# A change to a kernel

A Trainium2 kernel in Tile. Each change is traced through the code before it is run; then its result is given, and at the end why.

## The inputs

From the reference program:

~~~python
kernel_name = 'mk_cond_resid_d2_seqx_r2_4a87ed'
_drawn_inputs = setup_inputs
def setup_inputs(seed: int=0):
    np.random.seed(seed)
    _w = jnp.asarray
    def _rec_inputs():
        import jax
        import jax.numpy as jnp
        _rk = jax.random.key(seed)
        x = -0.000125 + 0.9999 * jax.random.normal(jax.random.fold_in(_rk, 1), (4, 1024, 512), jnp.float32)
        _lenS = 1024 - jax.random.randint(jax.random.fold_in(_rk, 7), (4,), 0, max(1, 1024 // 4) + 1, jnp.int32)
        _lenS2 = 1024 - jax.random.randint(jax.random.fold_in(_rk, 8), (4,), 0, max(1, 1024 // 4) + 1, jnp.int32)
        cond_1024 = 0.00513981 + 1.0024 * jax.random.normal(jax.random.fold_in(_rk, 11), (4, 512), jnp.float32)
        return (x, cond_1024)
    x, cond_1024 = _rec_inputs()
    def _L0_cond_setup():
        import jax, jax.numpy as jnp
        import numpy as np
        IN_FEATURES = 512
        OUT_FEATURES = 512
        BATCH = 32
        SEQ = 512
        EPS = 1e-08
        key = jax.random.key(seed)
        k1, k2, k3 = jax.random.split(key, 3)
        Efou = jax.random.normal(k1, (BATCH, SEQ, IN_FEATURES), dtype=jnp.float32)
        y = jax.random.normal(k2, (BATCH, IN_FEATURES), dtype=jnp.float32)
        weight = jax.random.normal(k3, (IN_FEATURES, OUT_FEATURES), dtype=jnp.float32)
        return {'Efou': Efou, 'y': y, 'weight': weight}
    _L0_cond_all = _L0_cond_setup()
    _L0_cond_in = {k: v for k, v in _L0_cond_all.items() if k in ('weight',)}
    del _L0_cond_all
    def _L1_cond_setup():
        import jax, jax.numpy as jnp
        import numpy as np
        D, HS, HE, E, K = (512, 1024, 512, 8, 2)
        B, T = (4, 512)
        N_SHARED = 1
        key = jax.random.key(seed)
        ks = jax.random.split(key, 9)
        g = lambda k, shape, s: jax.random.normal(k, shape, jnp.float32) * s
        return {'x': g(ks[0], (B, T, D), 1.0), 't_emb': g(ks[1], (B, D), 1.0), 'router_W': g(ks[2], (2 * D, E), 0.01), 'router_bias': jnp.zeros((E,), jnp.float32), 'w1': g(ks[3], (D, HS), 0.02), 'w3': g(ks[4], (D, HS), 0.02), 'w2': g(ks[5], (HS, D), 0.02), 'W1e': g(ks[6], (E, D, HE), 0.02), 'W2e': g(ks[7], (E, HE, D), 0.02)}
    _L1_cond_all = _L1_cond_setup()
    _L1_cond_in = {k: v for k, v in _L1_cond_all.items() if k in ('router_W', 'router_bias', 'w1', 'w3', 'w2', 'W1e', 'W2e')}
    del _L1_cond_all
    return {'x': x, 'cond_1024': cond_1024, 'L0_cond_weight': _L0_cond_in['weight'], 'L1_cond_router_W': _L1_cond_in['router_W'], 'L1_cond_router_bias': _L1_cond_in['router_bias'], 'L1_cond_w1': _L1_cond_in['w1'], 'L1_cond_w3': _L1_cond_in['w3'], 'L1_cond_w2': _L1_cond_in['w2'], 'L1_cond_W1e': _L1_cond_in['W1e'], 'L1_cond_W2e': _L1_cond_in['W2e']}
def setup_inputs(seed=0):
    import zlib
    import numpy as np
    out = dict(_drawn_inputs(seed))
    spreads = {'L1_cond_router_bias': (0.0, 0.769)}
    factors = {'L1_cond_router_W': 19.985}
    for name, (base, spread) in spreads.items():
        noise = np.random.default_rng([zlib.crc32(name.encode()), seed]).standard_normal(out[name].shape)
        drawn = base * np.exp(spread * noise) if base else spread * noise
        out[name] = jnp.asarray(drawn.astype(out[name].dtype))
    for name, factor in factors.items():
        out[name] = (out[name] * factor).astype(out[name].dtype)
    return out
~~~

## The kernel

This version passes the check below.

~~~python
import math
from contextlib import ExitStack
import concourse.bass as bass
import concourse.tile as tile
from concourse import mybir
from concourse._compat import with_exitstack
from concourse.bass import ds, ts
FP = mybir.dt.float32
I32 = mybir.dt.int32
U32 = mybir.dt.uint32
AF = mybir.ActivationFunctionType
ALU = mybir.AluOpType
AX = mybir.AxisListType
P = 128
Q = 32
TB = 512
GS = 256
EPS = 1e-8
DENOM_MIN = 1e-9
LOWEST = -3.0e38
TAIL = 2
WARM = 5
@with_exitstack
def kernel_body(
    ctx: ExitStack,
    tc: tile.TileContext,
    x: bass.AP,
    cond: bass.AP,
    w0: bass.AP,
    router_w: bass.AP,
    router_bias: bass.AP,
    w1: bass.AP,
    w3: bass.AP,
    w2: bass.AP,
    w1e: bass.AP,
    w2e: bass.AP,
    out: bass.AP,
):
    nc = tc.nc
    B, S, D = x.shape
    HS = w1.shape[1]
    E, _, HE = w1e.shape
    N = B * S
    KC = D // P
    NB = N // TB
    NS = TB // P
    NT = N // P
    BPB = S // TB
    HSC = HS // P
    HC = HE // P
    SUB = GS // P
    SEGS = GS // Q
    NSLOT = 2 * N // GS + E - 1
    ROWS = NSLOT * GS
    LINES = ROWS // Q
    scale = 1.0 / math.sqrt(D)
    third = 1.0 / 3.0
    early = NB - TAIL
    x_f = x.rearrange("b s d -> (b s) d")
    out_f = out.rearrange("b s d -> (b s) d")
    ctx.enter_context(tc.manual_schedule())
    const = ctx.enter_context(tc.tile_pool(name="const", bufs=1))
    big = ctx.enter_context(tc.tile_pool(name="big", bufs=early))
    keep = ctx.enter_context(tc.tile_pool(name="keep", bufs=TAIL))
    shw = ctx.enter_context(tc.tile_pool(name="shw", bufs=1))
    dram = ctx.enter_context(tc.tile_pool(name="dram", bufs=1, space=bass.MemoryType.DRAM))
    ps_a = ctx.enter_context(tc.tile_pool(name="ps_a", bufs=4, space=bass.MemoryType.PSUM))
    ps_b = ctx.enter_context(tc.tile_pool(name="ps_b", bufs=4, space=bass.MemoryType.PSUM))
    def bank_a(name):
        return ps_a.tile([P, TB], FP, tag="a", name=name)
    def bank_b(name):
        return ps_b.tile([P, TB], FP, tag="b", name=name)
    x1_d = dram.tile([N, D], FP, name="x1_d")
    ys_d = dram.tile([ROWS, D], FP, name="ys_d")
    base_d = dram.tile([early * TB, D], FP, name="base_d")
    tok_d = dram.tile([ROWS, 1], I32, name="tok_d")
    x1_segs = x1_d.rearrange("n (g c) -> (n g) c", c=P)
    def rows_to_features(eng, tile_ap, dram_2d):
        v = dram_2d.rearrange("(g k j) o -> g j k o", g=KC, k=KC, j=Q)
        for g in range(KC):
            eng.dma_start(out=tile_ap[ts(g, Q)], in_=v[g])
    def load_segments(eng, tile_ap, dram_rows):
        v = dram_rows.rearrange("(q i) (g c) -> g i q c", i=Q, c=P)
        for g in range(KC):
            eng.dma_start(out=tile_ap[ts(g, Q)], in_=v[g])
    def store_segments(eng, dram_rows, tile_ap):
        v = dram_rows.rearrange("(q i) (g c) -> g i q c", i=Q, c=P)
        for g in range(KC):
            eng.dma_start(out=v[g], in_=tile_ap[ts(g, Q)])
    idx = [const.tile([P, NT], I32, name=f"idx{i}") for i in range(2)]
    gate = [const.tile([P, NT], FP, name=f"gate{i}") for i in range(2)]
    owner = const.tile([1, NSLOT], I32, name="owner")
    toks = const.tile([P, LINES], I32, name="toks")
    bias_sb = const.tile([P, E], FP, name="bias_sb")
    score = const.tile([P, NT, E], FP, name="score")
    dmod = const.tile([P, KC * B], FP, name="dmod")
    t_logit = const.tile([P, B, E], FP, name="t_logit")
    w1_sb = shw.tile([P, KC, HS], FP, name="w1_sb")
    w3_sb = shw.tile([P, KC, HS], FP, name="w3_sb")
    w2_sb = shw.tile([P, HSC, D], FP, name="w2_sb")
    lin_ctx = ctx.enter_context(ExitStack())
    lin0 = lin_ctx.enter_context(tc.tile_pool(name="lin0", bufs=1))
    lseg = lin_ctx.enter_context(tc.tile_pool(name="lseg", bufs=3))
    lin = lin_ctx.enter_context(tc.tile_pool(name="lin", bufs=2))
    cond_sb = lin0.tile([B, D], FP, name="cond_sb")
    cond_p = lin0.tile([B, KC, P], FP, name="cond_p")
    ident4 = lin0.tile([B, B], FP, name="ident4")
    w0_sb = lin0.tile([P, KC, D], FP, name="w0_sb")
    condT = lin0.tile([P, KC, B], FP, name="condT")
    ysT = lin0.tile([P, KC, B], FP, name="ysT")
    ys2 = lin0.tile([P, KC, B], FP, name="ys2")
    var = lin0.tile([P, KC * B], FP, name="var")
    newt = lin0.tile([P, KC * B], FP, name="newt")
    prod = lin0.tile([P, KC, B, E], FP, name="prod")
    rw_sb = lin0.tile([P, KC, E], FP, name="rw_sb")
    segs, xTs, x1T = {}, {}, {}
    HALF = TB // 2
    def load_segments_part(eng, blk, lo, n):
        v = x_f[ds(blk * TB + lo, n)].rearrange("(q i) (g c) -> g i q c", i=Q, c=P)
        for g in range(KC):
            eng.dma_start(out=segs[blk][ts(g, Q), ds(lo // Q, n // Q)], in_=v[g])
    def load_x(eng, blk):
        segs[blk] = lseg.tile([P, TB // Q, P], FP, tag="seg", name=f"seg{blk}")
        load_segments_part(eng, blk, 0, TB)
    nc.gpsimd.dma_start(out=cond_sb, in_=cond)
    rows_to_features(nc.sync, w0_sb, w0)
    segs[0] = lseg.tile([P, TB // Q, P], FP, tag="seg", name="seg0")
    load_segments_part(nc.scalar, 0, 0, HALF)
    load_segments_part(nc.scalar, 0, HALF, HALF)
    idle = lin0.tile([P, TB], FP, name="idle")
    nc.vector.memset(idle, 0.0)
    pz = bank_b("pz")
    for _ in range(WARM):
        nc.tensor.matmul(pz, lhsT=idle[:, :P], rhs=idle, start=True, stop=True)
    nc.scalar.activation(newt, idle[:, : KC * B], AF.Square)
    nc.gpsimd.memset(ident4, 0.0)
    nc.gpsimd.affine_select(
        out=ident4, in_=ident4, compare_op=ALU.not_equal, fill=1.0, base=0, pattern=[[-1, B]], channel_multiplier=1
    )
    ones = const.tile([P, 2 * P], FP, name="ones")
    nc.gpsimd.memset(ones, 1.0)
    rows_to_features(nc.gpsimd, rw_sb, router_w[ds(D, D)])
    nc.gpsimd.dma_start(out=bias_sb, in_=router_bias.partition_broadcast(P))
    nc.vector.tensor_copy(
        cond_p.rearrange("b k (g j) -> b g k j", g=KC), cond_sb.rearrange("b (g k j) -> b g k j", g=KC, k=KC)
    )
    pc = bank_b("pc")
    for k in range(KC):
        nc.tensor.transpose(pc[:, ds(k * B, B)], cond_p[:, k], ident4)
    nc.vector.tensor_copy(condT, pc[:, : KC * B].rearrange("p (k b) -> p k b", b=B))
    nc.vector.tensor_scalar(ysT, condT, scale, None, ALU.mult)
    nc.vector.tensor_tensor(ys2, ysT, ysT, ALU.mult)
    before = const.tile([P, P], FP, name="before")
    nc.gpsimd.memset(before, 0.0)
    nc.gpsimd.affine_select(
        out=before, in_=before, compare_op=ALU.is_ge, fill=1.0, base=0, pattern=[[-1, P]], channel_multiplier=1
    )
    falling = const.tile([P, NT, E], FP, name="falling")
    for e in range(E):
        nc.gpsimd.memset(falling[:, :, e : e + 1], float(E - e))
    steps = const.tile([P, NSLOT], FP, name="steps")
    nc.gpsimd.iota(steps, pattern=[[1, NSLOT]], base=0, channel_multiplier=0, allow_small_or_imprecise_dtypes=True)
    token = const.tile([P, NT], I32, name="token")
    nc.gpsimd.iota(token, pattern=[[P, NT]], base=0, channel_multiplier=1)
    part = const.tile([P, 1], FP, name="part")
    for g in range(KC):
        nc.gpsimd.memset(part[ts(g, Q)], float(g))
    nc.gpsimd.memset(toks, 0)
    nc.gpsimd.dma_start(out=tok_d.rearrange("(p c) o -> p (c o)", p=P), in_=toks[:, : ROWS // P])
    def by_chunk(ap):
        return ap.rearrange("p (g k j) -> p k g j", g=KC, k=KC)
    def new_wm(b):
        return lin.tile([P, KC, KC, P], FP, tag="wm", name=f"wm{b}")
    def modulate(wm, b, k):
        nc.vector.tensor_scalar(
            wm[:, k].rearrange("p k (g j) -> p k g j", g=KC),
            by_chunk(w0_sb[:, k, :]),
            ysT[:, k, b : b + 1],
            None,
            ALU.mult,
        )
    def new_xT(blk):
        xTs[blk] = lin.tile([P, KC, TB], FP, tag="xT", name=f"xT{blk}")
    def turn_x(blk, k, lo=0, n=TB):
        nc.vector.transpose(xTs[blk][:, k, ds(lo, n)], segs[blk][:, ds(lo // Q, n // Q), ts(k, Q)])
    w0sq = keep.tile([P, KC, KC, P], FP, tag="keep", name="w0sq")
    wms = {0: new_wm(0)}
    new_xT(0)
    for k in range(KC):
        modulate(wms[0], 0, k)
        turn_x(0, k, 0, HALF)
        nc.scalar.activation(
            w0sq[:, k].rearrange("p k (g j) -> p k g j", g=KC), by_chunk(w0_sb[:, k, :]), AF.Square
        )
    for k in range(KC):
        turn_x(0, k, HALF, HALF)
    for k in range(KC):
        nc.vector.tensor_tensor(
            prod[:, k],
            condT[:, k, :].unsqueeze(2).to_broadcast([P, B, E]),
            rw_sb[:, k, :].unsqueeze(1).to_broadcast([P, B, E]),
            ALU.mult,
        )
    load_x(nc.scalar, 1)
    load_x(nc.scalar, 2)
    pd = bank_b("pd")
    def norm_product(i):
        oc, k = i // KC, i % KC
        nc.tensor.matmul(
            pd[:, ds(oc * B, B)], lhsT=w0sq[:, k, oc, :], rhs=ys2[:, k, :], start=(k == 0), stop=(k == KC - 1)
        )
    def norm():
        pt = bank_b("pt")
        for k in range(KC):
            nc.tensor.matmul(
                pt[:, : B * E],
                lhsT=ones[:, :P],
                rhs=prod[:, k].rearrange("p b e -> p (b e)"),
                start=(k == 0),
                stop=(k == KC - 1),
            )
        nc.vector.tensor_scalar(var, pd[:, : KC * B], EPS, None, ALU.add)
        nc.scalar.activation(newt, var, AF.Sqrt)
        nc.vector.reciprocal(dmod, newt)
        nc.vector.tensor_tensor(newt, dmod, dmod, ALU.mult)
        nc.vector.tensor_tensor(newt, newt, var, ALU.mult)
        nc.vector.tensor_scalar(newt, newt, -0.5, 1.5, ALU.mult, ALU.add)
        nc.vector.tensor_tensor(dmod, dmod, newt, ALU.mult)
        nc.vector.tensor_copy(t_logit, pt[:, : B * E].rearrange("p (b e) -> p b e", e=E))
    def residual(blk, oc, pa):
        b = blk // BPB
        nc.vector.scalar_tensor_tensor(
            x1T[blk][:, oc, :], pa, dmod[:, ds(oc * B + b, 1)], xTs[blk][:, oc, :], ALU.mult, ALU.add
        )
    def turn_back(blk, ks):
        if blk not in backs:
            backs[blk] = lin.tile([P, TB // Q, P], FP, tag="back", name=f"back{blk}")
        for k in ks:
            nc.vector.transpose(backs[blk][:, :, ts(k, Q)], x1T[blk][:, k, :])
        if ks[-1] == KC - 1:
            store_segments(nc.sync, x1_d[ts(blk, TB)], backs[blk])
    backs = {}
    for blk in range(NB):
        b = blk // BPB
        if blk >= early:
            x1T[blk] = keep.tile([P, KC, TB], FP, tag="keep", name=f"x1T{blk}")
        else:
            x1T[blk] = big.tile([P, KC, TB], FP, tag="big", name=f"x1T{blk}")
        bank = bank_b if blk % 2 else bank_a
        pas = [bank(f"pl{blk}_{oc}") for oc in range(KC)]
        def product(oc, k, lo=0, n=TB):
            nc.tensor.matmul(
                pas[oc][:, ds(lo, n)],
                lhsT=wms[b][:, k, oc, :],
                rhs=xTs[blk][:, k, ds(lo, n)],
                start=(k == 0),
                stop=(k == KC - 1),
            )
        if blk == 0:
            for k in range(KC):
                for oc in range(KC):
                    product(oc, k, 0, HALF)
            for k in range(KC):
                for oc in range(KC):
                    product(oc, k, HALF, HALF)
                    norm_product(k * KC + oc)
            new_xT(1)
            for k in range(KC):
                turn_x(1, k)
            norm()
        elif blk + 1 < NB:
            new_xT(blk + 1)
        if (blk + 1) % BPB == 0 and blk + 1 < NB:
            wms[b + 1] = new_wm(b + 1)
        for oc in range(KC):
            if blk > 0:
                for k in range(KC):
                    product(oc, k)
            if blk + 1 < NB:
                if blk > 0:
                    turn_x(blk + 1, oc)
                if (blk + 1) % BPB == 0:
                    modulate(wms[b + 1], b + 1, oc)
            residual(blk, oc, pas[oc])
            if blk > 0:
                turn_back(blk - 1, [oc])
        if 2 < blk + 2 < NB:
            load_x(nc.sync, blk + 2)
        if blk == 0:
            rows_to_features(nc.sync, w1_sb, w1)
        if blk == 1:
            rows_to_features(nc.sync, w3_sb, w3)
        if blk == 3:
            nc.sync.dma_start(out=w2_sb, in_=w2.rearrange("(k p) d -> p k d", p=P))
    def wide(v):
        return v.unsqueeze(2).to_broadcast([P, NT, E])
    later = {}
    rt_ctx = ctx.enter_context(ExitStack())
    def row_tile(name):
        return later["row"].tile([P, D], FP, tag="row", name=name)
    def open_pools():
        lin_ctx.close()
        for name, bufs in (("hpool", 3), ("tmp", 2), ("row", 18)):
            later[name] = ctx.enter_context(tc.tile_pool(name=name, bufs=bufs))
        rt = rt_ctx.enter_context(tc.tile_pool(name="rt", bufs=1))
        later["rw"] = rt.tile([P, D, E], FP, name="rw")
        nc.gpsimd.dma_start(
            out=later["rw"].rearrange("p f e -> p (f e)"),
            in_=router_w[:D].rearrange("f e -> (f e)").partition_broadcast(P),
        )
        later["waste"] = rt.tile([P, D], FP, name="waste")
        for name in ("sel", "hit", "one", "two"):
            later[name] = rt.tile([P, NT, E], FP, name=name)
        for name in ("picked", "run"):
            later[name] = rt.tile([P, E, NT], FP, name=name)
        for name in ("top", "den", "live", "half"):
            later[name] = rt.tile([P, NT], FP, name=name)
        for name in ("cnt", "shift", "ns", "upto"):
            later[name] = rt.tile([P, E], FP, name=name)
        later["last"] = rt.tile([P, E + 1], FP, name="last")
        later["full"] = rt.tile([P, E, N // GS], FP, name="full")
        later["edge"] = rt.tile([P, N // GS], FP, name="edge")
        later["own"] = rt.tile([P, NSLOT, E], FP, name="own")
        later["ownf"] = rt.tile([P, NSLOT], FP, name="ownf")
        later["high"] = rt.tile([P, NT], I32, name="high")
        later["low"] = rt.tile([P, NT], I32, name="low")
        later["addr"] = [rt.tile([P, NT], I32, name=f"addr{i}") for i in range(2)]
        later["toks_raw"] = rt.tile([P, LINES], I32, name="toks_raw")
    def score_tile(t):
        r = held.pop(t)
        for e in range(E):
            nc.vector.tensor_tensor_reduce(
                out=later["waste"],
                in0=r,
                in1=later["rw"][:, :, e],
                scale=1.0,
                scalar=t_logit[:, t // (S // P), e : e + 1],
                op0=ALU.mult,
                op1=ALU.add,
                accum_out=score[:, t, e : e + 1],
            )
    def sigmoid():
        nc.scalar.activation(score, score, AF.Sigmoid)
    def pick(onehot):
        sel, hit, top = later["sel"], later["hit"], later["top"]
        nc.vector.tensor_reduce(top, sel, AX.X, ALU.max)
        nc.vector.tensor_tensor(hit, sel, wide(top), ALU.is_equal)
        nc.vector.tensor_tensor(hit, hit, falling, ALU.mult)
        nc.vector.tensor_reduce(top, hit, AX.X, ALU.max)
        nc.vector.tensor_tensor(onehot, falling, wide(top), ALU.is_equal)
    def pick_first():
        nc.vector.tensor_tensor(later["sel"], score, bias_sb.unsqueeze(1).to_broadcast([P, NT, E]), ALU.add)
        pick(later["one"])
    def pick_second():
        one, two, sel = later["one"], later["two"], later["sel"]
        nc.vector.scalar_tensor_tensor(sel, one, LOWEST, sel, ALU.mult, ALU.add)
        pick(two)
    def count():
        one, two, picked, run, last, cnt = (later[n] for n in ("one", "two", "picked", "run", "last", "cnt"))
        nc.vector.tensor_tensor(picked.rearrange("p e t -> p t e"), one, two, ALU.add)
        nc.vector.tensor_tensor_scan(
            run.rearrange("p e t -> p (e t)"), ones, picked.rearrange("p e t -> p (e t)"), 0.0, ALU.mult, ALU.add
        )
        nc.vector.memset(last[:, 0:1], 0.0)
        nc.vector.tensor_copy(last[:, 1:].unsqueeze(2), run[:, :, NT - 1 : NT])
        nc.vector.tensor_tensor(cnt, last[:, 1:], last[:, :E], ALU.subtract)
    def across():
        pp = bank_a("pp")
        later["pp"] = pp
        nc.tensor.matmul(pp[:, :E], lhsT=before, rhs=later["cnt"], start=True, stop=True)
        nc.tensor.matmul(pp[:, ds(E, E)], lhsT=ones[:, :P], rhs=later["cnt"], start=True, stop=True)
    def slots_of_experts():
        pp, cnt, shift, last, edge, full, ns, upto, own, ownf = (
            later[n] for n in ("pp", "cnt", "shift", "last", "edge", "full", "ns", "upto", "own", "ownf")
        )
        nc.vector.tensor_tensor(shift, pp[:, :E], last[:, :E], ALU.subtract)
        nc.vector.tensor_copy(cnt, pp[:, ds(E, E)])
        nc.vector.tensor_scalar(edge, steps[:, : N // GS], float(GS), None, ALU.mult)
        nc.vector.tensor_tensor(
            full,
            cnt.unsqueeze(2).to_broadcast([P, E, N // GS]),
            edge.unsqueeze(1).to_broadcast([P, E, N // GS]),
            ALU.is_gt,
        )
        nc.vector.tensor_reduce(ns, full, AX.X, ALU.add)
        nc.vector.tensor_tensor_scan(upto, ones[:, :E], ns, 0.0, ALU.mult, ALU.add)
        nc.vector.tensor_tensor(
            own,
            steps.unsqueeze(2).to_broadcast([P, NSLOT, E]),
            upto.unsqueeze(1).to_broadcast([P, NSLOT, E]),
            ALU.is_ge,
        )
        nc.vector.tensor_reduce(ownf, own, AX.X, ALU.add)
        nc.vector.tensor_scalar(owner, ownf[0:1, :], float(E - 1), None, ALU.min)
    def positions():
        run, picked, shift, upto, ns, hit, top = (
            later[n] for n in ("run", "picked", "shift", "upto", "ns", "hit", "top")
        )
        nc.vector.tensor_tensor(upto, upto, ns, ALU.subtract)
        nc.vector.scalar_tensor_tensor(shift, upto, float(GS), shift, ALU.mult, ALU.add)
        nc.vector.tensor_tensor(run, run, picked, ALU.subtract)
        nc.vector.tensor_tensor(run, run, shift.unsqueeze(2).to_broadcast([P, E, NT]), ALU.add)
        for onehot, i in ((later["one"], 0), (later["two"], 1)):
            nc.vector.tensor_tensor(hit, onehot, run.rearrange("p e t -> p t e"), ALU.mult)
            nc.vector.tensor_reduce(top, hit, AX.X, ALU.add)
            nc.vector.tensor_copy(idx[i], top)
    def addresses():
        high, low = later["high"], later["low"]
        for i in range(2):
            nc.vector.tensor_scalar(high, idx[i], 5, None, ALU.arith_shift_right)
            nc.vector.tensor_scalar(low, idx[i], Q - 1, None, ALU.bitwise_and)
            nc.vector.scalar_tensor_tensor(later["addr"][i], low, float(LINES), high, ALU.mult, ALU.add)
    def gates():
        hit, den, live, top, half = (later[n] for n in ("hit", "den", "live", "top", "half"))
        for onehot, g in ((later["one"], gate[0]), (later["two"], gate[1])):
            nc.vector.tensor_tensor(hit, onehot, score, ALU.mult)
            nc.vector.tensor_reduce(g, hit, AX.X, ALU.add)
        nc.vector.tensor_tensor(den, gate[0], gate[1], ALU.add)
        nc.vector.tensor_scalar(live, den, DENOM_MIN, None, ALU.is_gt)
        nc.vector.tensor_scalar(den, den, DENOM_MIN, None, ALU.add)
        nc.vector.reciprocal(top, den)
        nc.vector.tensor_tensor(top, top, live, ALU.mult)
        nc.vector.tensor_scalar(half, live, -0.5, 0.5, ALU.mult, ALU.add)
        for g in gate:
            nc.vector.tensor_tensor(g, g, top, ALU.mult)
            nc.vector.tensor_tensor(g, g, half, ALU.add)
            nc.vector.tensor_scalar(g, g, third, None, ALU.mult)
    scatters = []
    def scatter(ts_):
        for t in ts_:
            for i in range(2):
                ins = nc.gpsimd.indirect_dma_start(
                    out=tok_d,
                    out_offset=bass.IndirectOffsetOnAxis(ap=later["addr"][i][:, t : t + 1].bitcast(U32), axis=0),
                    in_=token[:, t : t + 1],
                    in_offset=None,
                    bounds_check=ROWS - 1,
                )
                for other in scatters:
                    tc.declare_no_dep(ins.ins, other.ins, reason="positions are distinct")
                scatters.append(ins)
    def read_tokens():
        raw = later["toks_raw"]
        v = tok_d.rearrange("(i l) o -> i (l o)", i=Q)
        for g in range(KC):
            nc.sync.dma_start(out=raw[ts(g, Q)], in_=v)
    def segment_index():
        nc.vector.tensor_scalar(toks, later["toks_raw"], float(KC), part, ALU.mult, ALU.add)
    held = {}
    def fetch_row(t, rows_d):
        held[t] = row_tile(f"row{t}")
        nc.sync.dma_start(out=held[t], in_=rows_d[ts(t, P)])
    class Shared:
        py = {}
        def __init__(self, blk, hc):
            self.blk, self.hc = blk, hc
        def products(self):
            blk, hc = self.blk, self.hc
            if hc == 0:
                self.py[blk] = [bank_b(f"ps{blk}_{s}") for s in range(NS)]
            p1 = bank_a(f"p1_{blk}_{hc}")
            for k in range(KC):
                nc.tensor.matmul(
                    p1, lhsT=w1_sb[:, k, ts(hc, P)], rhs=x1T[blk][:, k, :], start=(k == 0), stop=(k == KC - 1)
                )
            p3 = bank_a(f"p3_{blk}_{hc}")
            for k in range(KC):
                nc.tensor.matmul(
                    p3, lhsT=w3_sb[:, k, ts(hc, P)], rhs=x1T[blk][:, k, :], start=(k == 0), stop=(k == KC - 1)
                )
            self.p1, self.p3 = p1, p3
        def activate(self):
            blk, hc = self.blk, self.hc
            act = later["tmp"].tile([P, TB], FP, tag="act", name=f"act{blk}_{hc}")
            nc.scalar.activation(act, self.p1, AF.Silu)
            self.h = later["hpool"].tile([P, TB], FP, tag="h", name=f"h{blk}_{hc}")
            nc.vector.tensor_tensor(self.h, act, self.p3, ALU.mult)
        def first(self):
            self.products()
            self.activate()
        def second(self):
            blk, hc = self.blk, self.hc
            for s in range(NS):
                nc.tensor.matmul(
                    self.py[blk][s],
                    lhsT=self.h[:, ts(s, P)],
                    rhs=w2_sb[:, hc, :],
                    start=(hc == 0),
                    stop=(hc == HSC - 1),
                )
            if blk < early and HSC - 1 > hc >= HSC - 1 - NS:
                fetch_row(blk * NS + hc - (HSC - 1 - NS), x1_d)
            if hc == HSC - 1:
                for s in range(NS):
                    t = blk * NS + s
                    r = held.pop(t)
                    nc.vector.scalar_tensor_tensor(r, self.py[blk][s], third, r, ALU.mult, ALU.add)
                    if blk < early:
                        nc.scalar.dma_start(out=base_d[ts(t, P)], in_=r)
                    else:
                        nc.sync.dma_start(out=out_f[ts(t, P)], in_=r)
    weights, rows, xg = {}, {}, {}
    def fetch_weights(j):
        ev = nc.values_load(owner[0:1, j : j + 1], engines=[mybir.EngineType.SP], min_val=0, max_val=E - 1)
        wa = big.tile([P, KC, HE], FP, tag="big", name=f"wa{j}")
        wb = big.tile([P, HC, D], FP, tag="big", name=f"wb{j}")
        va = w1e.rearrange("e (g k j) h -> e g j k h", g=KC, k=KC, j=Q)
        for g in range(KC):
            nc.sync.dma_start(out=wa[ts(g, Q)], in_=va[ds(ev, 1), g][0])
        nc.sync.dma_start(out=wb, in_=w2e.rearrange("e (k p) d -> e p k d", p=P)[ds(ev, 1)][0])
        weights[j] = (wa, wb)
    def gather_rows(j):
        seg = later["xseg"].tile([P, SEGS, P], FP, tag="xseg", name=f"xseg{j}")
        for q in range(SEGS):
            c = j * SEGS + q
            nc.gpsimd.indirect_dma_start(
                out=seg[:, q, :],
                out_offset=None,
                in_=x1_segs,
                in_offset=bass.IndirectOffsetOnAxis(ap=toks[:, c : c + 1].bitcast(U32), axis=0),
                bounds_check=N * KC - 1,
            )
        rows[j] = seg
    def turn_rows(j):
        xg[j] = later["xg"].tile([P, KC, GS], FP, tag="xg", name=f"xg{j}")
        for k in range(KC):
            nc.vector.transpose(xg[j][:, k, :], rows[j][:, :, ts(k, Q)])
    class Slot:
        def __init__(self, j):
            self.j = j
        def first(self):
            j = self.j
            if j + 1 < NSLOT:
                turn_rows(j + 1)
            self.h = later["hs"].tile([P, HC, GS], FP, tag="hs", name=f"hs{j}")
            per = TB // GS
            for hp in range(HC // per):
                ph = ps_a.tile([P, per, GS], FP, tag="a", name=f"ph{j}_{hp}")
                for i in range(per):
                    for k in range(KC):
                        nc.tensor.matmul(
                            ph[:, i],
                            lhsT=weights[j][0][:, k, ts(hp * per + i, P)],
                            rhs=xg[j][:, k, :],
                            start=(k == 0),
                            stop=(k == KC - 1),
                        )
                nc.scalar.activation(self.h[:, ts(hp, per), :], ph, AF.Gelu)
            if j + 3 < NSLOT:
                gather_rows(j + 3)
        def second(self):
            j = self.j
            for s in range(SUB):
                py = bank_b(f"py{j}_{s}")
                for hc in range(HC):
                    nc.tensor.matmul(
                        py, lhsT=self.h[:, hc, ts(s, P)], rhs=weights[j][1][:, hc, :], start=(hc == 0), stop=(hc == HC - 1)
                    )
                r = row_tile(f"yr{j}_{s}")
                nc.vector.tensor_copy(r, py)
                nc.scalar.dma_start(out=ys_d[ds(j * GS + s * P, P)], in_=r)
            if j + 3 < NSLOT:
                fetch_weights(j + 3)
    picks = {}
    def gather_picks(t):
        fetch_row(t, base_d if t < early * NS else x1_d)
        picks[t] = [row_tile(f"y{t}_{i}") for i in range(2)]
        for i in range(2):
            nc.gpsimd.indirect_dma_start(
                out=picks[t][i],
                out_offset=None,
                in_=ys_d,
                in_offset=bass.IndirectOffsetOnAxis(ap=idx[i][:, t : t + 1].bitcast(U32), axis=0),
                bounds_check=ROWS - 1,
            )
    def add_picks(t):
        for i, y in enumerate(picks.pop(t)):
            nc.vector.scalar_tensor_tensor(held[t], y, gate[i][:, t : t + 1], held[t], ALU.mult, ALU.add)
        if t < early * NS:
            nc.sync.dma_start(out=out_f[ts(t, P)], in_=held.pop(t))
    def open_slot_pools():
        rt_ctx.close()
        for name, bufs in (("hs", 2), ("xg", 2), ("xseg", 3)):
            later[name] = ctx.enter_context(tc.tile_pool(name=name, bufs=bufs))
    units = [Shared(blk, hc) for blk in range(early) for hc in range(HSC)]
    units += [Slot(j) for j in range(NSLOT)]
    late = len(units)
    units += [Shared(blk, hc) for blk in range(early, NB) for hc in range(HSC)]
    tasks = {u: [] for u in range(len(units))}
    for t in range(NT):
        u = 1 + t * 2 // 3
        tasks[u - 1].append(lambda t=t: fetch_row(t, x1_d))
        tasks[u].append(lambda t=t: score_tile(t))
    at = 2 + (NT - 1) * 2 // 3
    for u, work in (
        (at, [sigmoid, pick_first]),
        (at + 1, [pick_second, count]),
        (at + 2, [across, slots_of_experts]),
        (at + 3, [positions, addresses, lambda: scatter(range(3))]),
        (at + 4, [gates]),
        (at + 17, [read_tokens]),
        (at + 18, [segment_index, open_slot_pools, lambda: gather_rows(0)]),
        (at + 19, [lambda: gather_rows(1)]),
        (at + 20, [lambda: gather_rows(2)]),
        (at + 22, [lambda: turn_rows(0)]),
        (4 * HSC, [lambda: fetch_weights(0)]),
        (4 * HSC + 2, [lambda: fetch_weights(1)]),
        (early * HSC, [lambda: fetch_weights(2)]),
    ):
        tasks[u] += work
    for i in range(3, NT):
        tasks[at + 4 + (i - 3) // 3].append(lambda i=i: scatter([i]))
    share = early * NS // TAIL
    for blk in range(early, NB):
        at = late + (blk - early) * HSC
        mine = [blk * NS + s for s in range(NS)] + [(blk - early) * share + i for i in range(share)]
        for i, t in enumerate(mine):
            u = at + 1 + i * (HSC - 2) // len(mine)
            tasks[u].append(lambda t=t: gather_picks(t))
            tasks[u + 1].insert(0, lambda t=t: add_picks(t))
    units[0].products()
    turn_back(NB - 1, range(KC))
    open_pools()
    units[0].activate()
    for task in tasks[0]:
        task()
    for u in range(1, len(units)):
        units[u].first()
        units[u - 1].second()
        for task in tasks[u]:
            task()
    units[-1].second()
_INS = [
    "x",
    "cond_1024",
    "L0_cond_weight",
    "L1_cond_router_W",
    "L1_cond_router_bias",
    "L1_cond_w1",
    "L1_cond_w3",
    "L1_cond_w2",
    "L1_cond_W1e",
    "L1_cond_W2e",
]
_OUTS = [((4, 1024, 512), "float32")]
def kernel(**inputs):
    import numpy as _np
    import concourse.bacc as _bacc
    import concourse.tile as _tile
    from concourse import mybir as _mybir
    from concourse.bass_utils import run_bass_kernel_spmd as _run
    nc = _bacc.Bacc("TRN2", target_bir_lowering=False, num_devices=1)
    arrays, args = {}, []
    for name in _INS:
        a = _np.ascontiguousarray(inputs[name])
        arrays[f"in_{name}_dram"] = a
        args.append(nc.dram_tensor(f"in_{name}_dram", a.shape, _mybir.dt.from_np(a.dtype), kind="ExternalInput").ap())
    for i, (shape, dtype) in enumerate(_OUTS):
        dt = _mybir.dt.from_np(_np.dtype(dtype))
        args.append(nc.dram_tensor(f"out_{i}_dram", shape, dt, kind="ExternalOutput").ap())
    with _tile.TileContext(nc) as tc:
        kernel_body(tc, *args)
    r = _run(nc, [arrays], core_ids=[0])
    got = tuple(r.results[0][f"out_{i}_dram"] for i in range(len(_OUTS)))
    return got[0]
~~~

## The check

Each version is built for the chip and then run in the instruction-level simulator with its race detector on. The run must end, and the outputs must be finite and agree with the reference within bounds. A version can fail by a data race, a semaphore race, a deadlock, NaN or inf, wrong values, a read of memory that it has not written, or a refusal by the build. The simulator fills memory that was never written with NaN and refuses most reads of bytes that still belong to an earlier tile. Tile gives a tile its slot at its first write; tiles of one tag take their slots in the order in which the code first writes them, while other ready work may be reordered; a deadlock over slots is found when the kernel is built.

## Change 1, to the kernel above

~~~diff
--- before.py
+++ after.py
@@ -50,7 +50,8 @@
     HC = HE // P
     SUB = GS // P
     SEGS = GS // Q
-    NSLOT = 2 * N // GS + E - 1
+    SURE = 2 * N // GS
+    NSLOT = SURE + E - 1
     ROWS = NSLOT * GS
     LINES = ROWS // Q
     scale = 1.0 / math.sqrt(D)
@@ -90,6 +91,7 @@
     idx = [const.tile([P, NT], I32, name=f"idx{i}") for i in range(2)]
     gate = [const.tile([P, NT], FP, name=f"gate{i}") for i in range(2)]
     owner = const.tile([1, NSLOT], I32, name="owner")
+    spare = const.tile([1, 1], I32, name="spare")
     toks = const.tile([P, LINES], I32, name="toks")
     bias_sb = const.tile([P, E], FP, name="bias_sb")
     score = const.tile([P, NT, E], FP, name="score")
@@ -392,6 +394,7 @@
         )
         nc.vector.tensor_reduce(ownf, own, AX.X, ALU.add)
         nc.vector.tensor_scalar(owner, ownf[0:1, :], float(E - 1), None, ALU.min)
+        nc.vector.tensor_scalar(spare, upto[0:1, E - 1 : E], float(SURE), None, ALU.subtract)
     def positions():
         run, picked, shift, upto, ns, hit, top = (
             later[n] for n in ("run", "picked", "shift", "upto", "ns", "hit", "top")
@@ -425,6 +428,8 @@
             nc.vector.tensor_tensor(g, g, top, ALU.mult)
             nc.vector.tensor_tensor(g, g, half, ALU.add)
             nc.vector.tensor_scalar(g, g, third, None, ALU.mult)
+    def load_spare():
+        later["spare"] = nc.values_load(spare[0:1, 0:1], min_val=0, max_val=E - 1)
     scatters = []
     def scatter(ts_):
         for t in ts_:
@@ -527,10 +532,10 @@
             nc.vector.transpose(xg[j][:, k, :], rows[j][:, :, ts(k, Q)])
     class Slot:
         def __init__(self, j):
-            self.j = j
+            self.j, self.end = j, NSLOT
         def first(self):
             j = self.j
-            if j + 1 < NSLOT:
+            if j + 1 < self.end:
                 turn_rows(j + 1)
             self.h = later["hs"].tile([P, HC, GS], FP, tag="hs", name=f"hs{j}")
             per = TB // GS
@@ -546,7 +551,7 @@
                             stop=(k == KC - 1),
                         )
                 nc.scalar.activation(self.h[:, ts(hp, per), :], ph, AF.Gelu)
-            if j + 3 < NSLOT:
+            if j + 3 < self.end:
                 gather_rows(j + 3)
         def second(self):
             j = self.j
@@ -559,7 +564,7 @@
                 r = row_tile(f"yr{j}_{s}")
                 nc.vector.tensor_copy(r, py)
                 nc.scalar.dma_start(out=ys_d[ds(j * GS + s * P, P)], in_=r)
-            if j + 3 < NSLOT:
+            if j + 3 < self.end:
                 fetch_weights(j + 3)
     picks = {}
     def gather_picks(t):
@@ -583,7 +588,7 @@
         for name, bufs in (("hs", 2), ("xg", 2), ("xseg", 3)):
             later[name] = ctx.enter_context(tc.tile_pool(name=name, bufs=bufs))
     units = [Shared(blk, hc) for blk in range(early) for hc in range(HSC)]
-    units += [Slot(j) for j in range(NSLOT)]
+    units += [Slot(j) for j in range(SURE)]
     late = len(units)
     units += [Shared(blk, hc) for blk in range(early, NB) for hc in range(HSC)]
     tasks = {u: [] for u in range(len(units))}
@@ -598,6 +603,7 @@
         (at + 2, [across, slots_of_experts]),
         (at + 3, [positions, addresses, lambda: scatter(range(3))]),
         (at + 4, [gates]),
+        (at + 5, [load_spare]),
         (at + 17, [read_tokens]),
         (at + 18, [segment_index, open_slot_pools, lambda: gather_rows(0)]),
         (at + 19, [lambda: gather_rows(1)]),
@@ -625,8 +631,21 @@
     for task in tasks[0]:
         task()
     for u in range(1, len(units)):
+        if u == late:
+            last = units[u - 1]
+            for n in tc.Switch(later["spare"], E):
+                last.end = SURE + n
+                prev = last
+                for j in range(SURE, SURE + n):
+                    unit = Slot(j)
+                    unit.end = SURE + n
+                    unit.first()
+                    prev.second()
+                    prev = unit
+                prev.second()
         units[u].first()
-        units[u - 1].second()
+        if u != late:
+            units[u - 1].second()
         for task in tasks[u]:
             task()
     units[-1].second()
~~~

### Trace

1. The diff, hunk by hunk.
 - `SURE = 2 * N // GS` is 32, and `NSLOT` stays 39. ROWS = 9984 and LINES = 312 are unchanged.
 - `spare` is a new const tile [1, 1] I32, 4 bytes of data.
 - `slots_of_experts` gains one Vector write of `spare` from `upto[0:1, 7:8]`.
 - `load_spare` reads it into registers with no engine list.
 - `Slot` gets `end`, which bounds `turn_rows`, `gather_rows` and `fetch_weights`.
 - The unit list holds 32 slots instead of 39, so `late` = 48 + 32 = 80.
 - `load_spare` is a task at unit 27.
 - At u = 80 a `tc.Switch` over eight cases emits slot 31's second half and n extra slots. They touch tags hs, xg, xseg, big, row, a and b, plus `ys_d`.

2. Range of the value. The counts sum to 2·4096 = 8192. The sum of ceil(count/256) is at least 32. Each of eight experts rounds up by less than one, so the sum is below 40 and at most 39. `spare` is therefore 0..7, which matches `max_val=E - 1` and the eight cases.

3. Is `upto` still inclusive when it is read? The new line follows the scan, and the exclusive form is made later by `tensor_tensor(upto, upto, ns, ALU.subtract)` in `positions`. upto[7] is the total slot count, a small integer exact in fp32. Both operands start at partition 0 in SBUF and are legal for VectorE. `spare` is written at unit 24 and loaded at unit 27, and it lives in `const`, which `rt_ctx.close()` does not touch.

4. Do the moved task indices hold? `at` = 2 + 20 = 22. The last scatter task is 26 + 28//3 = 35, `read_tokens` is at 39, the gathers at 40 to 42, `turn_rows(0)` at 44, and `fetch_weights(2)` at 48. All lie before unit 80. The tail tasks use `late` and move with it.

5. First and middle slots. Slot 0 at u = 48 turns rows 1 and gathers rows 3. Its second half at u = 49 fetches weights 3. Slot 15 does the same with 16 and 18. These have `end` = 39, so their bounds are as before.

6. State on reaching u = 80. `Slot(31).first()` ran at u = 79 with `end` = 39: `turn_rows(32)` and `gather_rows(34)` are emitted. `Slot(30).second()` emitted `fetch_weights(33)`. Live or reserved:
 - hs: hs31, with hs30 finished.
 - xg: xg31 finished, xg32 filled.
 - xseg: 33 and 34, with 32 already turned.
 - big (six buffers): wa/wb 31, 32 and 33, where wa31 has no reader left.

7. Data through the cases. Case 0 emits only slot 31's second half, with `end` = 32, so no fetch. Case 1 uses xg32 and weights 32, both from outside. Case 2 turns 33 and uses weights 33. Case 3 has slot 31's second half fetch weights 34 (34 < 35). Case 7 gathers 35 to 38 and fetches 34 to 38. The Python dict entries that do not come from outside are rewritten in each case that reads them before they are read, so no case reads a handle made only in another. The indices are right.

8. Are unused rows read? `idx` positions lie inside each expert's slots, all below 256·(32 + spare). `gather_picks` thus names only rows of `ys_d` that a slot wrote. Rows 32 to 34 fetched needlessly index with `toks`, whose unused entries come from the zero fill of `tok_d`. Values are finite and in bounds.

9. Is the skipped `units[u - 1].second()` at u = 80 made up for? For n = 0, `prev` is slot 31, and `prev.second()` runs once. For n = 2 the order is 32.first, 31.second, 33.first, 32.second, 33.second. Every second half appears once on each path.

10. Slots of tag hs, with two buffers. `Slot(31).second()` reads `self.h[:, hc, ts(s, P)]`, and that read is traced in all eight cases. A tile's release depends on all its accessors, and a conditional block is scheduled as a discrete unit. Hence hs31 has accessors in cases 0 through 7, and its release can only follow the last of them.

11. Case 1: hs32 takes the buffer hs30 left, and that suffices. Case 2: its own hs32 takes that buffer, then `Slot(33).first()` writes hs33 with `nc.scalar.activation(self.h[:, ts(hp, per), :], ph, AF.Gelu)`. The only other buffer is hs31's. At run time case 2 has read hs31 by then, but the release also depends on the reads traced in cases 3 to 7, which come after case 2. The first write of hs33 needs a release that lies behind the block containing that write. That is a cycle over slots.

12. Does another tag escape this? Tag xg, two buffers: in case 2 xg33 takes xg31's buffer. In case 3 xg34 needs xg32 or xg33, and xg33 is first read by slot 33, after that turn. xg32 is read in cases 1 to 7, so the same cycle appears. Tag big: in case 3 wa34 takes wa31's buffer, and wb34 needs wb31, which all eight cases read. Tag xseg: case 4 puts 35 in 32's buffer. Case 5 puts 36 in that of rows33, whose readers are `turn_rows(33)` in cases 2 to 7. Several pools carry the pattern.

13. Row, a and b tags. The yr tiles, ph and py are allocated, written and read inside one case, so their accessors stay there. No outside tile of these tags is pending in the cases beyond what fits. These do not add a fault.

14. Ordering of memory. `ys_d` stores in the cases and the later picks are tracked accesses on the same DRAM tile. Tile emits those waits, so no race is visible. The printed lines do not show how `tc.Switch` treats releases for exclusive branches; a per-path release would remove step 11's cycle.

15. Weighing. Arithmetic, bounds, coverage of second halves and initialised reads all close. The open fault is the reuse, inside a case, of a buffer whose tile is also read in later cases: hs31 in case 2 first, then xg32, wb31 and rows33. With releases that depend on all accessors this is independent of data and found at build. The forecast is a slot deadlock, with a pass as the alternative if the switch releases per branch.

Verdict before the run: it deadlocks (chance of passing: 42 in 100).

### Result

The version deadlocked.

~~~text
DeadlockException: Deadlock detected!
Tile wa35_5489 (needed by I-5491, InstDMACopy from kernel.py::514) is waiting for a slot of tag 'big' of pool 'big' (bufs=6); all of that tag's slots are held by wa32_4943, wa33_5027, wb31_4860, wb32_4944, wb33_5028, wb34_5431.
If the tiles on a line above must be live at the same time, raise bufs= for their tag or give some of them another tag.
  line 680, in kernel: with _tile.TileContext(nc) as tc:
~~~

## Trying a fix

Step 12 found this: big tiles from outside `tc.Switch` stay held by reads traced in later cases. All six buffers hold wa32, wa33, wb31, wb32, wb33 and wb34, so wa35 waits. A repair must keep every recycled tile's readers inside one case; hs, xg and xseg share the slip.

~~~diff
--- before.py
+++ after.py
@@ -52,4 +52,5 @@
     SEGS = GS // Q
     SURE = 2 * N // GS
+    HEAD = SURE - 1
     NSLOT = SURE + E - 1
     ROWS = NSLOT * GS
@@ -533,5 +534,5 @@
     class Slot:
         def __init__(self, j):
-            self.j, self.end = j, NSLOT
+            self.j, self.end = j, HEAD
         def first(self):
             j = self.j
@@ -589,5 +590,5 @@
             later[name] = ctx.enter_context(tc.tile_pool(name=name, bufs=bufs))
     units = [Shared(blk, hc) for blk in range(early) for hc in range(HSC)]
-    units += [Slot(j) for j in range(SURE)]
+    units += [Slot(j) for j in range(HEAD)]
     late = len(units)
     units += [Shared(blk, hc) for blk in range(early, NB) for hc in range(HSC)]
@@ -633,13 +634,18 @@
     for u in range(1, len(units)):
         if u == late:
-            last = units[u - 1]
+            units[u - 1].second()
             for n in tc.Switch(later["spare"], E):
-                last.end = SURE + n
-                prev = last
-                for j in range(SURE, SURE + n):
+                end = SURE + n
+                for j in range(HEAD, min(HEAD + 3, end)):
+                    gather_rows(j)
+                    fetch_weights(j)
+                turn_rows(HEAD)
+                prev = None
+                for j in range(HEAD, end):
                     unit = Slot(j)
-                    unit.end = SURE + n
+                    unit.end = end
                     unit.first()
-                    prev.second()
+                    if prev is not None:
+                        prev.second()
                     prev = unit
                 prev.second()
~~~

Slots 0 to 30 finish before the switch and prefetch nothing beyond themselves. Each case runs slot 31 and its n extras with its own rows and weights, so no case is empty and no recycled tile has readers in two cases. Three slots fill six big and three xseg buffers, as at the pipeline's start. The risk is a second fault: register loads inside cases rise to 36, and waits across untaken branches remain untested. Chance of passing: 66 in 100.

The patched version passed the check.

The run confirms that the deadlock is gone and that the output agrees in the simulator; the patched version was not run on a chip. The patch cures the fault. It gives up the prefetch and overlap across the switch, slot 31 included. "A repair must keep" is too strong: leaving enough unpinned buffers would do. wb34 is fetched inside the case, not "from outside". No run shows hs, xg or xseg deadlocking.

## Why change 1 failed

The rule is that a tile's release depends on all its accessors, and every case traces its own reads. Tiles fetched before the switch and read in later cases therefore keep five of the six slots throughout what is likely case 4; only wa31's is free. That the case is the fifth is inferred.

Slot 31's second half takes that slot for wa34. wb34 gets it after `Slot(34).first()` has read wa34. wa35 must be written before `Slot(35).first()`, but wb34 is read in `Slot(34).second()`, which PE meets after that first half. Each waits for the other. The rule comes from the description of releases, and the holders confirm it.

In the original kernel the same six slots rotated in straight code, where no tile had a reader in a later exclusive case.

On a chip. The build stops while the instructions are being ordered, so no program exists and nothing reaches a chip.

The trace in hindsight. The kind of fault was found (step 10), but the waits named were wrong. Step 11, "The only other buffer is hs31's": hs32's buffer serves; PE finishes 33.first and runs 32.second, which frees it, while ScalarE waits to write hs33. Step 12, "so the same cycle appears": xg34 waits only for 33.first on PE, which does not need it. Also "wb34 needs wb31": it can follow wa34 in wa31's old slot, so case 3 completes. And "Case 5 puts 36 in that of rows33": rows33 is pinned, but 36 can take the buffer of rows35 once `turn_rows(35)` in 34.first has read it, and that turn does not need 36, so tag xseg adds no cycle there. Step 15, "hs31 in case 2 first": the message names wa35. The result settles what step 14 left open: releases are not per branch. Step 8 was not tested by the failing build; the patched version's outputs agree, though it no longer fetches rows 32 to 34 needlessly.

To carry over. When a rotating tile is filled before a `tc.Switch` and read in any of its cases, count it as pinned from its first write through all the cases, also in those that do not read it: its release lies behind the whole block. Then trace whether the remaining slots suffice, following each engine's own order before calling a wait a cycle.
